# A change to a kernel

A Trainium2 kernel in raw Bass. Each change is traced through the code before it is run; then its result is given, and at the end why.

## The inputs

From the reference program:

~~~python
kernel_name = 'mk_seq_preln_d2_jaxref_r8_3b0ab9'
~~~

The reference program's inputs, by name, type and shape:

~~~text
L0_attn_x: float32 [8, 256, 256]
L0_attn_w_qkv: float32 [256, 768]
L0_attn_w_out: float32 [256, 256]
L0_attn_q_gamma: float32 [16]
L0_attn_k_gamma: float32 [16]
L0_ffn_router_w: float32 [16, 256]
L0_ffn_router_bias: float32 [16]
L0_ffn_Wu: float32 [16, 256, 128]
L0_ffn_Wg: float32 [16, 256, 128]
L0_ffn_Wd: float32 [16, 128, 256]
L0_ffn_Su: float32 [1, 256, 256]
L0_ffn_Sg: float32 [1, 256, 256]
L0_ffn_Sd: float32 [1, 256, 256]
L1_attn_w_q: float32 [256, 256]
L1_attn_w_kv: float32 [32, 256]
L1_attn_w_proj: float32 [256, 256]
L1_attn_b_proj: float32 [256]
L1_ffn_router_w: float32 [256, 32]
L1_ffn_router_bias: float32 [32]
L1_ffn_w_gate: float32 [32, 256, 128]
L1_ffn_w_up: float32 [32, 256, 128]
L1_ffn_w_down: float32 [32, 128, 256]
L1_ffn_sw_gate: float32 [256, 256]
L1_ffn_sw_up: float32 [256, 256]
L1_ffn_sw_down: float32 [256, 256]
~~~

## The kernel

This version passes the check below. Parts that the changes do not touch are left out, as marked.

~~~python
from contextlib import ExitStack, contextmanager
import concourse.bass as bass
from concourse import mybir
F32 = mybir.dt.float32
F32R = mybir.dt.float32r
I32 = mybir.dt.int32
ALU = mybir.AluOpType
ACT = mybir.ActivationFunctionType
AX_X = mybir.AxisListType.X
P = 128
H = 256
FC = H // P
B, N = 8, 256
T = B * N
NT = T // P
TB = N // P
NH, HD = 16, 16
PAIRS = NH // 2
STK = 4 * HD
TRI = N + P
HV = 32
HALF_HEADS = NH // 2
NEG = -1e30
LN_EPS = 1e-5
RMS_EPS = 1e-6
RSQRT_GUESS = float(0x5F3759DF)
NEWTON = 3
BLK = 512
NBLK = T // BLK
TPB = BLK // P
WCOLS = 2 * FC * P + H
BIG = 3.0e38
NPB = 3
EXPERTS = (16, 32)
# ... lines 35 to 41 stand in the diff
    return T * TOPK[layer] // P + EXPERTS[layer] - 1
PE_ORDER = ("t0 t1 t2 a0 t3 a1 t4 a2 t5 a3 t6 a4 h0 t7 a5 g0 g1 a6 g2 g3 a7 g4 g5 g6 g7".split(),
            "t0 t1 t2 a0 t3 a1 t4 g0 a2 t5 g1 a3 t6 g2 a4 h0 t7 a5 g3 a6 g4 a7 g5".split())
ACT_ORDER = ("e0 e1 e2 e3 e4 e5 o0 s0 e6 s1 c0 e7 c1 c3 c5 c7 o1".split(),
             "e0 e1 e2 s0 e3 s1 e4 c0 e5 c1 o0 e6 e7 c3 c4 o1".split())
DVE_ORDER = ("l0 n0 l1 c2 c4 c6".split(), "l0 l1 c2 n0 c5".split())
def ds(start, size):
    return bass.DynSlice(start, size)
class Chain:
    def __init__(self, sem, per_round):
        self.sem, self.per_round = sem, per_round
        self.base = self.n = 0
    def start(self, r):
        self.base, self.n = r * self.per_round, 0
    def inc(self, ins):
        ins.then_inc(self.sem, 1)
        self.n += 1
    def wait(self, eng):
        eng.wait_ge(self.sem, self.base + self.n)
    def end(self):
        assert self.n == self.per_round, (self.n, self.per_round)
def wait(eng, sem, value):
    if isinstance(value, int) and value <= 0:
        return
    eng.wait_ge(sem, value)
# ... lines 67 to 79 left out
def prepare(nc, env, plain, weights, rope, tri_dram, dram):
    ident, ident_r, mask_r, sel_head, half_neg = (
        env["ident"], env["ident_r"], env["mask_r"], env["sel_head"], env["half_neg"])
    rope_c, rope_s, gam_q, gam_k, tab_c, tab_s = rope
    half = HD // 2
    with semaphores(nc) as make_sem, ExitStack() as ctx:
# ... lines 86 to 89 left out
        empty = ctx.enter_context(nc.sbuf_tensor("setup_empty", [P, max(row_width(0), row_width(1))], F32))
# ... lines 91 to 93 left out
        loaded = [make_sem(f"weights_loaded{i}") for i in range(len(weights))]
# ... lines 95 to 107 left out
        def _(sp):
            for dst, src in plain:
                sp.dma_start(dst, src).then_inc(plain_loaded, 16)
            sp.dma_start(tri[:], tri_dram).then_inc(tri_loaded, 16)
            sp.wait_ge(empty_made, 1)
            for layer, E in enumerate(EXPERTS):
                for e in range(E):
                    sp.dma_start(dram[layer]["rows"][e * REGION:e * REGION + P], empty[:, 0:row_width(layer)]
                                 ).then_inc(emptied, 16)
            sp.wait_ge(plain_loaded, 16 * len(plain))
            sp.wait_ge(emptied, 16 * sum(EXPERTS))
        @block.gpsimd
        def _(pool):
            nc.gpsimd.memset(half_neg[:], -0.5)
            nc.gpsimd.memset(ident[:], 0.0)
            nc.gpsimd.memset(mask[:], 0.0)
            nc.gpsimd.memset(head[:], 1.0).then_inc(made, 1)
            pool.wait_ge(made, 1)
            nc.gpsimd.affine_select(out=ident[:], in_=ident[:], compare_op=ALU.not_equal, fill=1.0, base=0,
                                    pattern=[[-1, P]], channel_multiplier=1)
            nc.gpsimd.affine_select(out=mask[:], in_=mask[:], compare_op=ALU.is_ge, fill=NEG, base=0,
                                    pattern=[[-1, P]], channel_multiplier=1)
            nc.gpsimd.affine_select(out=head[:], in_=head[:], compare_op=ALU.is_ge, fill=0.0, base=0,
                                    pattern=[[-2, NH]], channel_multiplier=1).then_inc(made, 1)
            pool.wait_ge(made, 2)
            nc.gpsimd.affine_select(out=head[:], in_=head[:], compare_op=ALU.is_ge, fill=0.0, base=1,
# ... lines 134 to 140 stand in the diff
            for (dram, *_), raw, sem in zip(weights, raws, loaded):
                act.dma_start(raw[:], dram).then_inc(sem, 16)
            act.dma_start(cs[:, 0], rope_c.rearrange("(t p) d -> p t d", p=P)).then_inc(rope_loaded, 16)
            act.dma_start(cs[:, 1], rope_s.rearrange("(t p) d -> p t d", p=P)).then_inc(rope_loaded, 16)
            act.dma_start(gam[:, 0], gam_q.partition_broadcast(P)).then_inc(rope_loaded, 16)
            act.dma_start(gam[:, 1], gam_k.partition_broadcast(P)).then_inc(rope_loaded, 16)
            for (_, _, hi, _), raw, sem in zip(weights, raws, loaded):
                act.wait_ge(sem, 16)
                nc.scalar.activation(hi[:], raw[:], ACT.Copy).then_inc(hi_done, 1)
        @block.vector
        def _(dve):
            dve.wait_ge(made, 3)
            nc.vector.tensor_copy(ident_r[:], ident[:])
            nc.vector.tensor_copy(mask_r[:], mask[:])
# ... lines 155 to 157 left out
            nc.vector.tensor_copy(env["ones_r"][:], head_ones[:].to_broadcast([P, P]))
            dve.wait_ge(tri_loaded, 16)
            nc.vector.tensor_copy(env["tri_r"][:], tri[:])
            nc.vector.tensor_copy(sel_head[:], head[:].unsqueeze(2).to_broadcast([P, NH, P])).then_inc(rounded, 1)
            for i, ((_, _, hi, lo), raw, sem) in enumerate(zip(weights, raws, loaded)):
                dve.wait_ge(sem, 16)
                dve.wait_ge(hi_done, i + 1)
                nc.vector.tensor_tensor(lo[:], raw[:], hi[:].bitcast(F32), ALU.subtract).then_inc(lo_done, 1)
            dve.wait_ge(rope_loaded, 64)
            for t in range(TB):
                nc.vector.tensor_tensor(tab_c[:, t], gam[:], cs[:, 0, t].unsqueeze(1).to_broadcast([P, 2, HD]),
                                        ALU.mult)
                for a, b in ((0, half), (half, 0)):
                    last = nc.vector.tensor_tensor(
                        tab_s[:, t, :, a:a + half], gam[:, :, b:b + half],
                        cs[:, 1, t, a:a + half].unsqueeze(1).to_broadcast([P, 2, half]), ALU.mult)
# ... lines 174 to 177 left out
def attention(nc, env, layer, wts):
    x, ident, ident_r, mask_r, sel_head, half_neg = (
        env["x"], env["ident"], env["ident_r"], env["mask_r"], env["sel_head"], env["half_neg"])
# ... lines 181 to 202 left out
        names, before = turns, uses(start_turns, b) + uses(first_turns, b) + uses(turns, b) * (s - 1)
# ... lines 204 to 214 left out
    with semaphores(nc) as make_sem, ExitStack() as ctx:
        def sb(name, shape, dt=F32):
            return ctx.enter_context(nc.sbuf_tensor(pre + name, shape, dt))
        def pb(name, shape):
            return ctx.enter_context(nc.psum_tensor(pre + name, shape, F32))
        def sem(name):
            return make_sem(pre + name)
# ... lines 222 to 225 left out
        y = sb("y", [P, TB, H])
# ... lines 227 to 253 left out
        ring = pb("ring", [P, 4, 512])
# ... lines 255 to 315 left out
        def table(tab, t, which, heads, lo=0, hi=HD):
            k = which.stop - which.start
            return tab[:, t, which, lo:hi].unsqueeze(2).to_broadcast([P, k, heads, hi - lo])
        def copy_group(copy, p, i):
# ... lines 320 to 323 left out
            if is_key:
                at = first - PAIRS
                copy(kT[p][0:STK, at:at + count, 0, cols], src[0:STK])
                last = copy(kT[p][STK:P, at:at + count, 1, cols], src[STK:P])
# ... lines 328 to 344 left out
        def _(pe):
            def proj_transpose(s):
                pe.wait_ge(y_ready, s + 1)
                turn_free(pe, s - 1, "yT")
                for c in range(FC):
                    for t in range(TB):
                        last = nc.tensor.transpose(t_bank("yT")[:, c * N + t * P:c * N + (t + 1) * P],
                                                   y[:, t, c * P:(c + 1) * P], ident[:])
# ... lines 353 to 439 left out
            def attend(s, p, j):
# ... lines 441 to 448 left out
                for hh in range(2):
                    h = 2 * j + hh
                    pr, vh, row, col = probs[:, j % NPB, hh], h if multi else 0, HV * (h % 4), N * (h // 4 % 2)
                    nc.tensor.matmul(ps_av[row:row + HV, col:col + N], v[p][:, 0, vh], pr[:, 0:N],
                                     start=col == 0, stop=False, skip_group_check=True)
                    last = nc.tensor.matmul(ps_av[row:row + HV, col + P:col + N], v[p][:, 1, vh], pr[:, N:TRI],
                                            start=False, stop=True, skip_group_check=True)
                last.then_inc(av_ps, 1)
            def half_transpose(s, half, during):
                pe.wait_ge(av_out, 2 * s + half + 1)
                turn_free(pe, during, f"half{half}")
                for t in range(TB):
                    for g in range(2):
                        at = (2 * t + g) * P
                        last = nc.tensor.transpose(t_bank(f"half{half}")[:, at:at + P],
                                                   av_sb[half][:, g, t * P:(t + 1) * P], ident[:])
                last.then_inc(half_ps, 1)
            def out_transpose(s):
# ... lines 467 to 469 left out
                for c in range(FC):
                    for t in range(TB):
                        last = nc.tensor.transpose(
                            t_bank("oT")[:, c * N + t * P:c * N + (t + 1) * P],
                            o[:, t].rearrange("p h d -> p (h d)")[:, c * P:(c + 1) * P], ident[:])
                last.then_inc(oT_ps, 1)
            def out_project(s, qk_out):
                turn_done(pe, s + 1, "oT")
                pe.wait_ge(qn_done, qk_out)
                for t in range(TB):
                    n = 0
                    for c in range(FC):
                        for a, w in split_passes(oT_hi, oT_lo, wout_hi, wout_lo):
                            last = nc.tensor.matmul(ps_p[:, t * H:(t + 1) * H], a[:, c, t * P:(t + 1) * P],
# ... lines 484 to 619 left out
        def _(dve):
            def ln_stats(s):
                dve_ln.start(s)
                for t in range(TB):
                    last = nc.vector.bn_stats(stats[:, t], x[:, ds(TB * s + t, 1)].rearrange("p a n -> p (a n)"))
# ... lines 625 to 630 left out
            def y_lo(s):
                dve.wait_ge(yT_hi_done, s + 1)
                wait(dve, qk_ps, TB * s)
                nc.vector.tensor_tensor(yT_lo[:].rearrange("p c n -> p (c n)"), t_bank("yT")[:],
                                        yT_hi[:].rearrange("p c n -> p (c n)").bitcast(F32),
                                        ALU.subtract).then_inc(t_out[bank["yT"]], 1)
            def sum_squares(s, t):
# ... lines 638 to 640 left out
                nc.vector.tensor_reduce(ss[:, t], sq[:, t].rearrange("p (h d) -> p h d", d=HD), AX_X,
                                        ALU.add).then_inc(ss_done, 1)
            def rms_rstd(s):
# ... lines 644 to 648 left out
                dve_rs.inc(nc.vector.tensor_scalar(v_, ss[:].rearrange("p t h -> p (t h)"), 1.0 / HD, RMS_EPS,
                                                   ALU.mult, ALU.add))
                dve_rs.wait(dve)
                dve_rs.inc(nc.vector.tensor_scalar(g.bitcast(I32), v_.bitcast(I32), -0.5, RSQRT_GUESS,
                                                   ALU.mult, ALU.add))
                for _ in range(NEWTON):
                    dve_rs.wait(dve)
                    dve_rs.inc(nc.vector.scalar_tensor_tensor(step, g, -0.5, g, ALU.mult, ALU.mult))
                    dve_rs.wait(dve)
                    dve_rs.inc(nc.vector.tensor_tensor(step, step, v_, ALU.mult))
                    dve_rs.wait(dve)
                    dve_rs.inc(nc.vector.scalar_tensor_tensor(g, step, 1.5, g, ALU.add, ALU.mult))
                dve_rs.wait(dve)
                dve_rs.end()
            def norm_qk(s, p, t):
# ... lines 664 to 669 left out
                if multi:
                    ins = nc.vector.tensor_tensor(dst, src, rs[:, t].unsqueeze(2).to_broadcast([P, NH + NK, HD]),
                                                  ALU.mult)
# ... lines 673 to 676 left out
            def rotate(s, t):
# ... lines 678 to 682 left out
                for (src, which), (dst, _) in zip(rot_parts(qn, t), rot_parts(rot_c, t)):
                    last = nc.vector.tensor_tensor(dst, src, table(tab_c, t, which, src.shape[2]), ALU.mult)
                dve_rot.inc(last)
                for (src, which), (dst, _) in zip(rot_parts(qn, t), rot_parts(rot_s, t)):
                    for a, b in ((0, half), (half, 0)):
                        last = nc.vector.tensor_tensor(dst[:, :, :, a:a + half], src[:, :, :, b:b + half],
                                                       table(tab_s, t, which, src.shape[2], a, a + half), ALU.mult)
# ... lines 690 to 692 left out
                nc.vector.tensor_tensor(rotated[:, t], rot_c[:, t], rot_s[:, t], ALU.add).then_inc(rot_done, 1)
            def stack_los(s, t):
                dve.wait_ge(stack_hi, TB * s + t + 1)
                wait(dve, group_ps, NF * s)
                nc.vector.tensor_tensor(q_stack(t)[:, :, 2:4], q_part(rotated, t),
                                        q_stack(t)[:, :, 0:2].bitcast(F32), ALU.subtract)
                nc.vector.tensor_tensor(k_stack(t)[:, :, :, 1], k_part(rotated, t),
                                        k_stack(t)[:, :, :, 0].bitcast(F32), ALU.subtract).then_inc(stack_lo, 1)
# ... lines 701 to 705 left out
            def stack_maxima(s):
# ... lines 707 to 714 left out
                nc.vector.tensor_tensor(max_stack[:, :, :, 1], neg_max[:], max_stack[:, :, :, 0].bitcast(F32),
                                        ALU.subtract).then_inc(max_stacked, 1)
                dve_max.end()
            def norm_half(s, half):
# ... lines 719 to 727 left out
                nc.vector.tensor_tensor(o[:, :, hs], out[:, :, :, 0:HD],
                                        recip[:, half].unsqueeze(3).to_broadcast([P, TB, HALF_HEADS, HD]),
                                        ALU.mult).then_inc(t_out[bank[f"half{half}"]], 1)
            def out_lo(s):
                dve.wait_ge(oT_hi_done, s + 1)
                nc.vector.tensor_tensor(oT_lo[:].rearrange("p c n -> p (c n)"), t_bank("oT")[:],
                                        oT_hi[:].rearrange("p c n -> p (c n)").bitcast(F32),
                                        ALU.subtract).then_inc(t_out[bank["oT"]], 1)
            def out_add(s):
                tiles = x[:, ds(TB * s, TB)]
# ... lines 738 to 740 left out
                nc.vector.tensor_tensor(tiles, ps_p[:].rearrange("p (t n) -> p t n", t=TB), tiles,
                                        ALU.add).then_inc(out_added, 1)
# ... lines 743 to 783 left out
            for i in range(2):
                for hh, rows in ((0, slice(STK, P)), (1, slice(0, STK))):
                    for c in range(kT[i].shape[1]):
                        nc.vector.tensor_copy(kT[i][rows, c, hh], zero[rows].to_broadcast([STK, N]))
# ... lines 788 to 806 left out
        def _(pool):
            def ln_rstd(s):
# ... lines 809 to 812 left out
                pool_ln.inc(nc.gpsimd.tensor_scalar(var_eps[:], mv[:, :, 1], LN_EPS, None, ALU.add))
# ... lines 814 to 816 left out
            def ln_apply(s):
                pool.wait_ge(rstd_ready, s + 1)
                wait(pool, yT_ps, s)
                pool_ln.inc(nc.gpsimd.tensor_tensor(y[:], x[:, ds(TB * s, TB)],
                                                    mv[:, :, 0].unsqueeze(2).to_broadcast([P, TB, H]),
                                                    ALU.subtract))
                pool_ln.wait(pool)
                nc.gpsimd.tensor_tensor(y[:], y[:], rstd[:].unsqueeze(2).to_broadcast([P, TB, H]),
                                        ALU.mult).then_inc(y_ready, 1)
            def add_bias(s):
# ... lines 827 to 830 left out
                tiles = x[:, ds(TB * s, TB)]
                nc.gpsimd.tensor_tensor(tiles, tiles, bias[:].unsqueeze(1).to_broadcast([P, TB, H]),
                                        ALU.add).then_inc(bias_added, 1)
# ... lines 834 to 856 left out
def gates_top2(nc, dve, sb, ch, shifted, exp_done, logits, bias, gates, expo, chosen, E):
# ... lines 858 to 865 left out
    def step(ins):
        ch.inc(ins)
        ch.wait(dve)
    nc.vector.memset(biased[:, :, E:EP], BIG)
    ch.inc(nc.vector.tensor_tensor(biased[:, :, 0:E], logits,
                                   bias[:].unsqueeze(1).to_broadcast([P, NT, E]), ALU.add))
    step(nc.vector.tensor_reduce(lmax[:], logits, AX_X, ALU.max))
    nc.vector.tensor_tensor(expo[:], logits, bc(lmax[:]), ALU.subtract).then_inc(shifted, 1)
    for t in range(NT):
        last = nc.vector.max(top[:, t], biased[:, t, 0:E])
# ... lines 876 to 878 left out
        last = nc.vector.match_replace(replaced[:, t], in_to_replace=top[:, t], in_values=biased[:, t],
                                       imm_value=-BIG)
# ... lines 881 to 884 left out
    step(nc.vector.tensor_reduce(total[:], expo[:], AX_X, ALU.add))
    step(nc.vector.reciprocal(total[:], total[:]))
    step(nc.vector.tensor_tensor(expo[:], expo[:], bc(total[:]), ALU.mult))
    step(nc.vector.tensor_tensor(expo[:], expo[:], chosen, ALU.mult))
    step(nc.vector.tensor_reduce(total[:], expo[:], AX_X, ALU.add))
    step(nc.vector.reciprocal(total[:], total[:]))
    step(nc.vector.tensor_tensor(gates, expo[:], bc(total[:]), ALU.mult))
    yield
def gates_groups(nc, dve, sb, ch, sig_done, logits, bias, gates, scores, chosen, E):
# ... lines 894 to 908 left out
    def step(ins):
        ch.inc(ins)
        ch.wait(dve)
    dve.wait_ge(sig_done, 1)
    nc.vector.memset(group[:, :, G:], BIG)
    step(nc.vector.tensor_tensor(biased[:], scores[:], bias[:].unsqueeze(1).to_broadcast([P, NT, E]),
                                 ALU.add))
# ... lines 916 to 925 left out
    step(nc.vector.tensor_tensor(group[:, :, 0:G], first[:], second[:], ALU.add))
    for t in range(NT):
        last = nc.vector.max(top[:, t], group[:, t, 0:G])
# ... lines 929 to 931 left out
        last = nc.vector.match_replace(group_out[:, t], in_to_replace=top[:, t], in_values=group[:, t],
                                       imm_value=-BIG)
    step(last)
    step(nc.vector.tensor_tensor(group_on[:], group_out[:, :, 0:G], group[:, :, 0:G], ALU.not_equal))
    step(nc.vector.tensor_tensor(
        masked[:].rearrange("p t (g e) -> p (t g) e", e=EG),
        biased[:].rearrange("p t (g e) -> p (t g) e", e=EG),
        group_on[:].rearrange("p t g -> p (t g)").unsqueeze(2).to_broadcast([P, NT * G, EG]), ALU.mult))
    step(nc.vector.tensor_scalar(masked[:], masked[:], 0.0, None, ALU.add))
    for t in range(NT):
        last = nc.vector.max(top[:, t], masked[:, t])
    step(last)
    for t in range(NT):
        last = nc.vector.match_replace(replaced[:, t], in_to_replace=top[:, t], in_values=masked[:, t],
                                       imm_value=-BIG)
# ... lines 947 to 949 left out
    step(nc.vector.tensor_tensor(scores[:], scores[:], chosen, ALU.mult))
    step(nc.vector.tensor_reduce(total[:], scores[:], AX_X, ALU.add))
    step(nc.vector.reciprocal(total[:], total[:]))
    step(nc.vector.scalar_tensor_tensor(gates, scores[:], SCALE,
                                        total[:].unsqueeze(2).to_broadcast([P, NT, E]), ALU.mult, ALU.mult))
    yield
def dispatch(nc, env, layer, moe, dram):
    x, ident, half_neg, tab, wres = env["x"], env["ident"], env["half_neg"], env["tab"], env["wres"]
    tri_r, ones_r = env["tri_r"], env["ones_r"]
    const, bias, router = moe["const"], moe["router_bias"], moe["router"]
    rows, w_all, w_shared = dram["rows"], dram["experts"], dram["shared"]
    E, K, RW, NB = EXPERTS[layer], TOPK[layer], row_width(layer), block_count(layer)
    pre = f"d{layer}_"
    dest_base = const[:, 0:NT]
    region_base = const[:, NT:NT + E]
    expert_col = const[0:E, NT + E:NT + E + 1]
# ... lines 966 to 972 stand in the diff
            return ctx.enter_context(nc.sbuf_tensor(pre + name, shape, dt))
        def pb(name, shape):
            return ctx.enter_context(nc.psum_tensor(pre + name, shape, F32))
        def sem(name):
            return make_sem(pre + name)
        X = sb("rows", [P, NT, RW])
        xT = sb("xT", [P, FC, T])
        ws = sb("ws", [P, 2, WCOLS])
        stats = [sb(f"stats{i}", [P, TB, 6]) for i in range(2)]
        mv = [sb(f"mv{i}", [P, TB, 2]) for i in range(2)]
        var_eps = [sb(f"var_eps{i}", [P, TB]) for i in range(2)]
        rstd = [sb(f"rstd{i}", [P, TB]) for i in range(2)]
        scores = sb("scores", [P, NT, E])
        chosen_r = sb("chosen_r", [P, NT, E], F32R)
        order = [sb(f"order{i}", [P, NT, PAD + E]) for i in range(2)]
        place = sb("place", [P, NT, E])
        place_top = sb("place_top", [P, NT, 8])
        place_at = sb("place_at", [P, NT, 8], I32)
        count_i = sb("count_i", [E, 1], I32)
        blocks_i = sb("blocks_i", [E, 1], I32)
# ... lines 993 to 1002 stand in the diff
        hid = [sb(f"hid{i}", [P, BLK]) for i in range(2)]
        ps_a = [pb(f"ps_a{i}", [P, BLK]) for i in range(2)]
        ps_b = [pb(f"ps_b{i}", [P, BLK]) for i in range(2)]
        ps_d = pb("ps_d", [P, TPB, H])
        ps_l = pb("ps_l", [P, 512])
        ps_r = pb("ps_r", [P, 512])
        logits = ps_l[:, 0:NT * E].rearrange("p (t e) -> p t e", e=E)
        shared_loaded = sem("shared_loaded")
        wres_loaded = sem("wres_loaded")
        stats_done = sem("stats_done")
        var_ready = sem("var_ready")
        eps_done = sem("eps_done")
        rstd_ready = sem("rstd_ready")
        y_ready = sem("y_ready")
# ... lines 1017 to 1030 left out
        tab_done = sem("tab_done")
# ... lines 1032 to 1044 left out
        def _(sp):
            sp.dma_start(ws[:], w_shared.rearrange("h p n -> p h n")).then_inc(shared_loaded, 16)
            for q in range(4):
                part = slice(q * E // 4, (q + 1) * E // 4)
                sp.dma_start(wres[:, part], w_all[part].rearrange("e p n -> p e n")).then_inc(wres_loaded, 16)
            sp.wait_ge(wres_loaded, 64)
        @block.gpsimd
        def _(pool):
            for s in range(B):
# ... lines 1054 to 1057 left out
                nc.gpsimd.tensor_scalar(var_eps[p][:], mv[p][:, :, 1], LN_EPS, None, ALU.add).then_inc(eps_done, 1)
# ... lines 1059 to 1063 left out
            for t in range(NT):
                for k in range(K):
                    nc.gpsimd.indirect_dma_start(
                        out=rows[:, :], out_offset=bass.IndirectOffsetOnAxis(ap=place_at[:, t, k:k + 1], axis=0),
                        in_=X[:, t], in_offset=None).then_inc(scattered[t % 4], 16)
# ... lines 1069 to 1071 left out
        def _(pe):
            def transpose(s):
                pe.wait_ge(y_ready, s + 1)
                wait(pe, xT_done, s - 1)
                for c in range(FC):
                    for t in range(TB):
                        last = nc.tensor.transpose(ps_a[s % 2][:, c * N + t * P:c * N + (t + 1) * P],
                                                   X[:, TB * s + t, c * P:(c + 1) * P], ident[:])
                last.then_inc(yT_ps, 1)
            def project(s):
                pe.wait_ge(xT_done, s + 1)
                for t in range(TB * s, TB * s + TB):
                    for c in range(FC):
                        last = nc.tensor.matmul(ps_l[:, t * E:(t + 1) * E], xT[:, c, t * P:(t + 1) * P],
# ... lines 1086 to 1088 left out
            def up(i):
# ... lines 1090 to 1094 left out
                for at, ps, done in ((U1, ps_a[p], a_ps), (U2, ps_b[p], b_ps)):
                    for c in range(FC):
                        last = nc.tensor.matmul(ps[:], ws[:, half, 2 * c * P + at:2 * c * P + at + P],
                                                xT[:, c, tokens], start=c == 0, stop=c == FC - 1)
                    last.then_inc(done, 1)
            def down(i):
# ... lines 1101 to 1103 left out
                for q in range(TPB):
                    last = nc.tensor.matmul(ps_d[:, q], hid[p][:, q * P:(q + 1) * P], ws[:, half, D:D + H],
                                            start=q % 2 == 0, stop=True, skip_group_check=True)
                last.then_inc(down_ps, 1)
            def ranks():
                pe.wait_ge(chosen_done, 1)
                nc.tensor.matmul(ps_r[:, 0:NT * E], tri_r[:], chosen_r[:].rearrange("p t e -> p (t e)"),
                                 start=True, stop=False, skip_group_check=True)
                for t in range(NT - 1):
                    n = NT - 1 - t
                    last = nc.tensor.matmul(
                        ps_r[:, (t + 1) * E:NT * E].rearrange("p (t e) -> p t e", e=E), ones_r[:],
# ... lines 1116 to 1118 left out
                for t in range(NT):
                    last = nc.tensor.matmul(ps_l[0:E, 0:2], chosen_r[:, t], ones_r[:, 0:2], start=t == 0,
                                            stop=t == NT - 1, skip_group_check=True)
                last.then_inc(count_ps, 1)
            def table():
                pe.wait_ge(blocks_done, 1)
                nc.tensor.matmul(ps_l[0:E, 8:9], before, blocks[:], start=True, stop=True,
# ... lines 1126 to 1128 left out
                nc.tensor.matmul(ps_r[:, 0:3 * NB], ones[:], lists[:], start=True, stop=True,
# ... lines 1130 to 1161 left out
        def _(dve):
            def step(ins):
                chain.inc(ins)
                chain.wait(dve)
# ... lines 1166 to 1168 left out
                for t in range(TB):
                    last = nc.vector.bn_stats(stats[p][:, t], x[:, TB * s + t])
                last.then_inc(stats_done, 1)
                dve.wait_ge(stats_done, s + 1)
                passed(dve, waited_dve)
                for t in range(TB):
                    last = nc.vector.bn_aggr(mv[p][:, t], stats[p][:, t])
                last.then_inc(var_ready, 1)
            def apply(s):
                p = s % 2
                dve.wait_ge(rstd_ready, s + 1)
                for t in range(TB):
                    last = nc.vector.tensor_scalar(X[:, TB * s + t, 0:H], x[:, TB * s + t], mv[p][:, t, 0:1],
                                                   rstd[p][:, t:t + 1], ALU.subtract, ALU.mult)
# ... lines 1183 to 1189 stand in the diff
            statistics(1)
            apply(0)
            for s in range(B):
                if s + 1 < B:
                    apply(s + 1)
                if s + 2 < B:
                    statistics(s + 2)
# ... lines 1197 to 1203 stand in the diff
            else:
                steps = gates_groups(nc, dve, sb, chain, scored, logits, bias, gates, scores, chosen, E)
            next(steps)
            nc.vector.tensor_copy(chosen_r[:], chosen).then_inc(chosen_done, 1)
            dve.wait_ge(chosen_done, 1)
            next(steps)
            cur, shift = 0, 1
            while shift < E:
                a, b = order[cur], order[1 - cur]
                step(nc.vector.tensor_tensor(b[:, :, PAD:], a[:, :, PAD:], a[:, :, PAD - shift:PAD - shift + E],
                                             ALU.add))
                cur, shift = 1 - cur, 2 * shift
            nc.vector.tensor_tensor(dests, order[cur][:, :, PAD - 1:PAD - 1 + E],
                                    dest_base.unsqueeze(2).to_broadcast([P, NT, E]), ALU.add).then_inc(rows_done, 1)
            dve.wait_ge(rank_ps, 1)
            step(nc.vector.tensor_tensor(place[:], ps_r[:, 0:NT * E].rearrange("p (t e) -> p t e", e=E),
                                         region_base.unsqueeze(1).to_broadcast([P, NT, E]), ALU.add))
            step(nc.vector.tensor_tensor(place[:], place[:], chosen_f, ALU.mult))
            for t in range(NT):
                last = nc.vector.max(place_top[:, t], place[:, t])
# ... lines 1224 to 1230 stand in the diff
            dve.wait_ge(blocks_done, 1)
            dve.wait_ge(first_ps, 1)
# ... lines 1233 to 1248 stand in the diff
                dve.wait_ge(b_ps, i + 1)
                wait(dve, down_ps, i - 1)
                nc.vector.tensor_tensor(hid[p][:], ps_b[p][:], act_out[p][:], ALU.mult).then_inc(hid_done, 1)
                dve.wait_ge(down_ps, i + 1)
                wait(dve, added, i + 1 - NBLK)
                nc.vector.tensor_tensor(x[:, blk * TPB:(blk + 1) * TPB], ps_d[:], x[:, blk * TPB:(blk + 1) * TPB],
                                        ALU.add).then_inc(added, 1)
# ... lines 1256 to 1266 stand in the diff
            return ctx.enter_context(nc.sbuf_tensor(pre + name, shape, dt))
        def pb(name, shape):
# ... lines 1269 to 1281 stand in the diff
        ps_u = [pb(f"ps_u{i}", [P, 512]) for i in range(2)]
        ps_h = [pb(f"ps_h{i}", [P, 512]) for i in range(2)]
        ps_y = [pb(f"ps_y{i}", [P, 512]) for i in range(2)]
        x_loaded = [sem(f"x_loaded{i}") for i in range(NX)]
        x_ps = sem("x_ps")
        xT_done = sem("xT_done")
        u_ps = sem("u_ps")
        act_done = sem("act_done")
        hid_done = sem("hid_done")
        h_ps = sem("h_ps")
# ... lines 1292 to 1299 stand in the diff
        sums = Chain(sem("sums"), 1000)
        out_stored = sem("out_stored")
        block = ctx.enter_context(nc.Block())
        def loaded(eng, b):
            eng.wait_ge(x_loaded[b % NX], 16 * (b // NX + 1))
        @block.sync
# ... lines 1306 to 1314 stand in the diff
                wait(sp, summed, t - NC + 1)
                sp.dma_start(yk[t % NC][:], parts[t * P * K:(t + 1) * P * K].rearrange("(p k) n -> p (k n)", k=K)
                             ).then_inc(yk_loaded[t % NC], 16)
        @block.tensor
        def _(pe):
            def turn(b):
                loaded(pe, b)
                wait(pe, xT_done, b - 1)
                for c in range(FC):
                    last = nc.tensor.transpose(ps_x[b % 2][:, c * P:(c + 1) * P], xg[b % NX][:, c * P:(c + 1) * P],
                                               ident[:])
                last.then_inc(x_ps, 1)
            def up(b, e):
                pe.wait_ge(xT_done, b + 1)
                wait(pe, hid_done, b - 1)
                for c in range(FC):
                    last = nc.tensor.matmul(ps_u[b % 2][:, 0:2 * P], xT[b % 2][:, c * P:(c + 1) * P],
                                            wres[:, ds(e, 1), 2 * c * P:2 * (c + 1) * P].rearrange("p a n -> p (a n)"),
                                            start=c == 0, stop=c == FC - 1)
                last.then_inc(u_ps, 1)
            def turn_hidden(b):
                pe.wait_ge(hid_done, b + 1)
                wait(pe, hT_done, b - 1)
                nc.tensor.transpose(ps_h[b % 2][:, 0:P], hid[b % 2][:], ident[:]).then_inc(h_ps, 1)
            def down(b, e):
                pe.wait_ge(hT_done, b + 1)
                wait(pe, y_done, b - 1)
                nc.tensor.matmul(ps_y[b % 2][:, 0:H], hT[b % 2][:],
                                 wres[:, ds(e, 1), D:D + H].rearrange("p a n -> p (a n)"),
# ... lines 1344 to 1347 left out
            for i in range(NB + 2):
                if i < NB:
                    owner[i] = pe.value_load(tab[0:1, i:i + 1], min_val=0, max_val=E - 1)
                    up(i, owner[i])
                if i + 2 < NB:
                    turn(i + 2)
                if 0 < i <= NB:
# ... lines 1355 to 1358 left out
        def _(act):
            def keep_x(b):
                act.wait_ge(x_ps, b + 1)
                wait(act, u_ps, b - 1)
                nc.scalar.activation(xT[b % 2][:], ps_x[b % 2][:, 0:H], ACT.Copy).then_inc(xT_done, 1)
# ... lines 1364 to 1373 left out
            for i in range(NB + 1):
                if i < NB:
                    silu(i)
                if i + 2 < NB:
                    keep_x(i + 2)
                if i > 0:
                    keep_hidden(i - 1)
            if out is not None:
                result = out.rearrange("b (t p) n -> p (b t) n", p=P)
                for q in range(4):
                    tiles = slice(q * NT // 4, (q + 1) * NT // 4)
                    act.wait_ge(summed, (q + 1) * NT // 4)
                    act.dma_start(result[:, tiles], x[:, tiles]).then_inc(out_stored, 16)
                act.wait_ge(out_stored, 64)
        @block.vector
        def _(dve):
            def multiply(b):
                dve.wait_ge(act_done, b + 1)
                wait(dve, h_ps, b - 1)
                nc.vector.tensor_tensor(hid[b % 2][:], act_out[b % 2][:], ps_u[b % 2][:, P:2 * P],
# ... lines 1394 to 1402 stand in the diff
                    multiply(i)
                if i >= 2:
                    weigh(i - 2)
            sums.start(0)
            for t in range(NT):
                part = yk[t % NC]
                dve.wait_ge(yk_loaded[t % NC], 16 * (t // NC + 1))
                n = K * H // 2
                while n >= H:
                    sums.inc(nc.vector.tensor_tensor(part[:, 0:n], part[:, 0:n], part[:, n:2 * n], ALU.add))
                    sums.wait(dve)
                    n //= 2
                nc.vector.tensor_tensor(x[:, t], part[:, 0:H], x[:, t], ALU.add).then_inc(summed, 1)
# ... lines 1416 to 1442 stand in the diff
        def sb(name, shape, dt=F32, to=ctx):
            return to.enter_context(nc.sbuf_tensor(name, shape, dt))
# ... lines 1445 to 1455 stand in the diff
        plain = [(env["x"][:], a["x"].rearrange("b (t p) n -> p (b t) n", p=P))]
        moe = []
        for layer, E in enumerate(EXPERTS):
            cols = a[f"moe_const{layer}"].shape[1]
            m = {"router": sb(f"router{layer}", [P, FC, E]), "router_bias": sb(f"router_bias{layer}_sb", [P, E]),
                 "const": sb(f"moe_const{layer}_sb", [P, cols])}
            plain += [(m["router"][:], a[f"router{layer}"].rearrange("(c p) n -> p c n", p=P)),
                      (m["router_bias"][:], a[f"router_bias{layer}"].partition_broadcast(P)),
                      (m["const"][:], a[f"moe_const{layer}"])]
            moe.append(m)
        attn1, attn0 = ExitStack(), ExitStack()
        env["ident_r"] = sb("ident_r", [P, P], F32R, attn1)
        env["mask_r"] = sb("mask_r", [P, P], F32R, attn1)
        env["sel_head"] = sb("sel_head", [P, NH, P], F32R, attn1)
        wts, weights = [{}, {}], []
        wts[1]["bias"] = sb("bias", [P, H], F32, attn1)
        for layer, to in ((1, attn1), (0, attn0)):
# ... lines 1473 to 1475 left out
            for name, cols in (("qkv", 3 * H if layer == 0 else H + 2 * HD), ("out", H)):
# ... lines 1477 to 1483 left out
        prepare(nc, env, plain, weights, (a["rope_cos"], a["rope_sin"], a["q_gamma"], a["k_gamma"],
                                          wts[0]["tab_c"], wts[0]["tab_s"]), a["tri"], dram)
        for layer, E in enumerate(EXPERTS):
            attention(nc, env, layer, wts[layer])
            (attn0, attn1)[layer].close()
            with nc.sbuf_tensor(f"wres{layer}", [P, E, WCOLS], F32) as wres:
                env["wres"] = wres
                dispatch(nc, env, layer, moe[layer], dram[layer])
                expert_blocks(nc, env, layer, dram[layer], out if layer == 1 else None)
def position_tables():
    import numpy as np
    f = np.float32
    inv = (f(1.0) / f(10000.0) ** (np.arange(0, HD, 2, dtype=f) / f(HD))).astype(f)
    pos = np.arange(N, dtype=f)
    ang = (pos[:, None] * inv[None, :]).astype(f)
    ang = np.concatenate([ang, ang], -1)
    sign = np.concatenate([-np.ones(HD // 2, f), np.ones(HD // 2, f)])
    cos, sin = np.cos(ang).astype(f), (np.sin(ang) * sign).astype(f)
    base = ((np.arange(0, HD, 2, dtype=f) + f(0.4 * HD)) / f(1.4 * HD)).astype(f)
    power = ((pos - N // 2) / f(64)).astype(f)
    scale = (base[None, :] ** power[:, None]).astype(f)
    scale = np.concatenate([scale, scale], -1)
    both = np.stack([scale, (f(1.0) / scale).astype(f)], 1) * f(HD ** -0.5)
    return {"rope_cos": cos, "rope_sin": sin, "xpos_cos": (cos[:, None] * both).astype(f),
            "xpos_sin": (sin[:, None] * both).astype(f)}
def expert_layout(first, second, down):
    import numpy as np
    e = first.shape[0]
    up = np.stack([w.reshape(e, FC, P, P).transpose(0, 2, 1, 3) for w in (first, second)], 3)
    return np.ascontiguousarray(np.concatenate([up.reshape(e, P, 2 * FC * P), down], -1))
def shared_layout(first, second, down):
    import numpy as np
    def halves(w):
        return np.stack([w[:, :P], w[:, P:]])
    return expert_layout(halves(first), halves(second), down.reshape(2, P, H))
def place_constants(layer):
# ... lines 1520 to 1532 stand in the diff
           L1_attn_w_kv, L1_attn_w_proj, L1_attn_b_proj, L1_ffn_router_w, L1_ffn_router_bias, L1_ffn_w_gate,
           L1_ffn_w_up, L1_ffn_w_down, L1_ffn_sw_gate, L1_ffn_sw_up, L1_ffn_sw_down):
    import numpy as np
    import concourse.bacc as bacc
    from concourse import mybir as mb
    from concourse.bass_utils import run_bass_kernel_spmd
    g = np.asarray
    arrays = {
        "x": g(L0_attn_x), "qkv0": g(L0_attn_w_qkv), "out0": g(L0_attn_w_out),
        "q_gamma": g(L0_attn_q_gamma), "k_gamma": g(L0_attn_k_gamma),
        "router0": g(L0_ffn_router_w).T, "router_bias0": g(L0_ffn_router_bias),
        "experts0": expert_layout(g(L0_ffn_Wu), g(L0_ffn_Wg), g(L0_ffn_Wd)),
        "shared0": shared_layout(g(L0_ffn_Su)[0], g(L0_ffn_Sg)[0], g(L0_ffn_Sd)[0]),
        "qkv1": np.concatenate([g(L1_attn_w_q), g(L1_attn_w_kv)], 0).T, "out1": g(L1_attn_w_proj).T,
# ... lines 1547 to 1550 left out
        "tri": np.triu(np.ones((P, P), np.float32), 1),
    }
    arrays.update(position_tables())
    arrays = {k: np.ascontiguousarray(v) for k, v in arrays.items()}
    nc = bacc.Bacc("TRN2", target_bir_lowering=False, num_devices=1)
    a = {k: nc.dram_tensor("in_" + k, v.shape, mb.dt.from_np(v.dtype), kind="ExternalInput").ap()
         for k, v in arrays.items()}
    out = nc.dram_tensor("out_0", (B, N, H), mb.dt.float32, kind="ExternalOutput").ap()
# ... lines 1559 to 1561 left out
~~~

## The check

Each version is built for the chip and then run in the instruction-level simulator with its race detector on. The run must end, and the outputs must be finite and agree with the reference within bounds. A version can fail by a data race, a semaphore race, a deadlock, NaN or inf, wrong values, a read of memory that it has not written, or a refusal by the build. The simulator fills memory that was never written with NaN and refuses most reads of bytes that still belong to an earlier tile.

## Change 1, to the kernel above

~~~diff
--- before.py
+++ after.py
@@ -35,7 +35,7 @@
 TOPK = (2, 8)
 PAD = 16
 REGION = P + T
-NOWHERE = float(1 << 20)
+NOWHERE = 1 << 20
 def row_width(layer):
     return H + 2 * EXPERTS[layer]
 def block_count(layer):
@@ -134,7 +134,7 @@
                                     pattern=[[2, NH]], channel_multiplier=-1).then_inc(made, 1)
             nc.gpsimd.memset(empty[:], 0.0).then_inc(zeroed, 1)
             pool.wait_ge(zeroed, 1)
-            nc.gpsimd.memset(empty[:, H:].rearrange("p (e two) -> p e two", two=2)[:, :, 1], NOWHERE
+            nc.gpsimd.memset(empty[:, H:].rearrange("p (e two) -> p e two", two=2)[:, :, 1].bitcast(I32), NOWHERE
                              ).then_inc(empty_made, 1)
         @block.scalar
         def _(act):
@@ -966,7 +966,7 @@
     region_col = const[0:E, NT + E + 1:NT + E + 2]
     before = const[0:E, NT + E + 2:NT + E + 2 + E]
     block_row = const[0:E, NT + 2 * E + 2:NT + 2 * E + 2 + NB]
-    slot_col, repeats = const[:, NT + 2 * E + 2 + NB:NT + 2 * E + 3 + NB], env["repeats"]
+    pair_col = const[0:E, NT + 2 * E + 2 + NB:NT + 2 * E + 3 + NB]
     U1, U2, D = 0, P, 4 * P
     with semaphores(nc) as make_sem, ExitStack() as ctx:
         def sb(name, shape, dt=F32):
@@ -993,10 +993,10 @@
         blocks = sb("blocks", [E, 1])
         first_block = sb("first_block", [E, 1])
         end_block = sb("end_block", [E, 1])
-        last_start = sb("last_start", [E, 1])
+        last_row = sb("last_row", [E, 1])
         owned = sb("owned", [E, NB])
         start = sb("start", [E, NB])
-        again = sb("again", [E, NB])
+        pair_at = sb("pair_at", [E, NB])
         lists = sb("lists", [E, 3 * NB])
         ones = sb("ones", [E, P])
         act_out = [sb(f"act_out{i}", [P, BLK]) for i in range(2)]
@@ -1183,7 +1183,6 @@
                 last.then_inc(y_ready, 1)
             chain.start(0)
             nc.vector.memset(ones[:], 1.0)
-            nc.vector.memset(repeats[:, :, 0], 0.0)
             for o in order:
                 step(nc.vector.memset(o[:, :, 0:PAD], 0.0))
             statistics(0)
@@ -1197,7 +1196,7 @@
             dve.wait_ge(l_ps, B)
             chosen = order[0][:, :, PAD:PAD + E]
             gates = X[:, :, H:RW].rearrange("p t (e two) -> p t e two", two=2)[:, :, :, 0]
-            dests = X[:, :, H:RW].rearrange("p t (e two) -> p t e two", two=2)[:, :, :, 1]
+            dests = X[:, :, H:RW].rearrange("p t (e two) -> p t e two", two=2)[:, :, :, 1].bitcast(I32)
             chosen_f = chosen_r[:].bitcast(F32)
             if layer == 0:
                 steps = gates_top2(nc, dve, sb, chain, shifted, scored, logits, bias, gates, scores, chosen, E)
@@ -1224,7 +1223,7 @@
             step(last)
             nc.vector.tensor_copy(place_at[:], place_top[:]).then_inc(placed, 1)
             dve.wait_ge(count_ps, 1)
-            nc.vector.tensor_scalar(last_start[:], ps_l[0:E, 0:1], -float(P), None, ALU.add)
+            nc.vector.tensor_scalar(last_row[:], ps_l[0:E, 0:1], region_col, -float(P), ALU.add, ALU.add)
             step(nc.vector.tensor_scalar(count_i[:], ps_l[0:E, 0:1], float(P - 1), None, ALU.add))
             step(nc.vector.tensor_scalar(blocks_i[:], count_i[:], 7, None, ALU.logical_shift_right))
             nc.vector.tensor_copy(blocks[:], blocks_i[:]).then_inc(blocks_done, 1)
@@ -1233,16 +1232,15 @@
             step(nc.vector.tensor_copy(first_block[:], ps_l[0:E, 8:9]))
             step(nc.vector.tensor_tensor(end_block[:], first_block[:], blocks[:], ALU.add))
             step(nc.vector.tensor_scalar(owned[:], block_row, first_block[:], None, ALU.is_ge))
-            nc.vector.tensor_scalar(start[:], block_row, first_block[:], float(P), ALU.subtract, ALU.mult)
+            nc.vector.tensor_scalar(start[:], block_row, first_block[:], -float(P), ALU.subtract, ALU.mult)
             step(nc.vector.scalar_tensor_tensor(owned[:], block_row, end_block[:], owned[:], ALU.is_lt, ALU.mult))
-            nc.vector.tensor_scalar(again[:], start[:], last_start[:], 0.0, ALU.subtract, ALU.max)
-            step(nc.vector.tensor_scalar(start[:], start[:], last_start[:], region_col, ALU.min, ALU.add))
+            step(nc.vector.tensor_scalar(start[:], start[:], last_row[:], None, ALU.add))
+            step(nc.vector.tensor_scalar(pair_at[:], start[:], float(RW // 2), pair_col, ALU.mult, ALU.add))
             nc.vector.tensor_scalar(lists[:, 0:NB], owned[:], expert_col, None, ALU.mult)
-            nc.vector.tensor_tensor(lists[:, 2 * NB:3 * NB], owned[:], again[:], ALU.mult)
+            nc.vector.tensor_tensor(lists[:, 2 * NB:3 * NB], owned[:], pair_at[:], ALU.mult)
             nc.vector.tensor_tensor(lists[:, NB:2 * NB], owned[:], start[:], ALU.mult).then_inc(lists_done, 1)
             dve.wait_ge(tab_ps, 1)
-            nc.vector.tensor_scalar(repeats[:, 0:NB, 1], ps_r[:, 2 * NB:3 * NB], slot_col, NOWHERE, ALU.is_gt, ALU.mult)
-            nc.vector.tensor_copy(tab[0:1, 0:2 * NB], ps_r[0:1, 0:2 * NB]).then_inc(tab_done, 1)
+            nc.vector.tensor_copy(tab[0:1, 0:3 * NB], ps_r[0:1, 0:3 * NB]).then_inc(tab_done, 1)
             for i in range(NU):
                 p, blk = i % 2, i % NBLK
                 dve.wait_ge(act_done, i + 1)
@@ -1256,11 +1254,12 @@
             dve.wait_ge(added, NU)
             dve.wait_ge(tab_done, 1)
 def expert_blocks(nc, env, layer, dram, out=None):
-    x, ident, tab, repeats, wres = env["x"], env["ident"], env["tab"], env["repeats"], env["wres"]
+    x, ident, tab, wres = env["x"], env["ident"], env["tab"], env["wres"]
     rows, parts = dram["rows"], dram["parts"]
     E, K, RW, NB = EXPERTS[layer], TOPK[layer], row_width(layer), block_count(layer)
     NX, NY, NC = 6, 4, 3
     D = 4 * P
+    pairs = rows.rearrange("r (q two) -> (r q) two", two=2)
     pre = f"e{layer}_"
     with semaphores(nc) as make_sem, ExitStack() as ctx:
         def sb(name, shape, dt=F32):
@@ -1269,13 +1268,12 @@
             return ctx.enter_context(nc.psum_tensor(pre + name, shape, F32))
         def sem(name):
             return make_sem(pre + name)
-        xg = [sb(f"xg{i}", [P, RW]) for i in range(NX)]
+        xg = [sb(f"xg{i}", [P, H]) for i in range(NX)]
+        pair = [sb(f"pair{i}", [P, 2]) for i in range(NY)]
         xT = [sb(f"xT{i}", [P, H]) for i in range(2)]
         act_out = [sb(f"act_out{i}", [P, P]) for i in range(2)]
         hid = [sb(f"hid{i}", [P, P]) for i in range(2)]
         hT = [sb(f"hT{i}", [P, P]) for i in range(2)]
-        gate = [sb(f"gate{i}", [P, 2]) for i in range(NY)]
-        dest = [sb(f"dest{i}", [P, 1], I32) for i in range(NY)]
         y = [sb(f"y{i}", [P, H]) for i in range(NY)]
         yk = [sb(f"yk{i}", [P, K * H]) for i in range(NC)]
         ps_x = [pb(f"ps_x{i}", [P, 512]) for i in range(2)]
@@ -1292,8 +1290,7 @@
         hT_done = sem("hT_done")
         y_ps = sem("y_ps")
         y_done = sem("y_done")
-        gated = sem("gated")
-        picked = sem("picked")
+        pair_loaded = [sem(f"pair_loaded{i}") for i in range(NY)]
         stored = [sem(f"stored{i}") for i in range(NY)]
         yk_loaded = [sem(f"yk_loaded{i}") for i in range(NC)]
         summed = sem("summed")
@@ -1306,9 +1303,13 @@
         def _(sp):
             for b in range(NB):
                 wait(sp, x_ps, b - NX + 1)
-                wait(sp, picked, b - NX + 1)
                 row = sp.value_load(tab[0:1, NB + b:NB + b + 1], min_val=0, max_val=E * REGION - P)
-                sp.dma_start(xg[b % NX][:], rows[ds(row, P)]).then_inc(x_loaded[b % NX], 16)
+                sp.dma_start(xg[b % NX][:], rows[ds(row, P), 0:H]).then_inc(x_loaded[b % NX], 16)
+                wait(sp, stored[b % NY], 16 * (b // NY))
+                at = sp.value_load(tab[0:1, 2 * NB + b:2 * NB + b + 1], min_val=0,
+                                   max_val=(E * REGION - P) * (RW // 2) + H // 2 + E - 1)
+                sp.dma_start(pair[b % NY][:], pairs[ds(at, P * (RW // 2))].rearrange("(p r) two -> p r two", p=P)[:, 0]
+                             ).then_inc(pair_loaded[b % NY], 16)
             for i in range(NY):
                 sp.wait_ge(stored[i], 16 * len(range(i, NB, NY)))
             for t in range(NT):
@@ -1394,9 +1395,9 @@
                                         ALU.mult).then_inc(hid_done, 1)
             def weigh(b):
                 dve.wait_ge(y_ps, b + 1)
-                dve.wait_ge(picked, b + 1)
+                dve.wait_ge(pair_loaded[b % NY], 16 * (b // NY + 1))
                 wait(dve, stored[b % NY], 16 * (b // NY))
-                nc.vector.tensor_scalar(y[b % NY][:], ps_y[b % 2][:, 0:H], gate[b % NY][:, 0:1], None,
+                nc.vector.tensor_scalar(y[b % NY][:], ps_y[b % 2][:, 0:H], pair[b % NY][:, 0:1], None,
                                         ALU.mult).then_inc(y_done, 1)
             for i in range(NB + 2):
                 if i < NB:
@@ -1416,27 +1417,13 @@
             dve.wait_ge(summed, NT)
         @block.gpsimd
         def _(pool):
-            def pick(b):
-                loaded(pool, b)
-                wait(pool, stored[b % NY], 16 * (b // NY))
-                e = pool.value_load(tab[0:1, b:b + 1], min_val=0, max_val=E - 1)
-                pair = xg[b % NX][:, H:RW].rearrange("p (e two) -> p e two", two=2)
-                nc.gpsimd.tensor_tensor(gate[b % NY][:], pair[:, ds(e, 1)].rearrange("p a two -> p (a two)"),
-                                        repeats[:, b], ALU.add).then_inc(gated, 1)
-                pool.wait_ge(gated, b + 1)
-                nc.gpsimd.tensor_copy(dest[b % NY][:], gate[b % NY][:, 1:2]).then_inc(picked, 1)
             def scatter(b):
                 pool.wait_ge(y_done, b + 1)
-                pool.wait_ge(picked, b + 1)
                 nc.gpsimd.indirect_dma_start(
-                    out=parts[:, :], out_offset=bass.IndirectOffsetOnAxis(ap=dest[b % NY][:, 0:1], axis=0),
+                    out=parts[:, :], out_offset=bass.IndirectOffsetOnAxis(ap=pair[b % NY][:, 1:2].bitcast(I32), axis=0),
                     in_=y[b % NY][:], in_offset=None, bounds_check=T * K - 1, oob_is_err=False
                 ).then_inc(stored[b % NY], 16)
-            pick(0)
-            pick(1)
             for b in range(NB):
-                if b + 2 < NB:
-                    pick(b + 2)
                 scatter(b)
 def layers(nc, a, out):
     with ExitStack() as ctx:
@@ -1445,11 +1432,10 @@
         env = {
             "x": sb("x", [P, NT, H]), "ident": sb("ident", [P, P]), "half_neg": sb("half_neg", [P, 1]),
             "tri_r": sb("tri_r", [P, P], F32R), "ones_r": sb("ones_r", [P, P], F32R),
-            "tab": sb("tab", [1, 2 * max(block_count(layer) for layer in range(2))], I32),
-            "repeats": sb("repeats", [P, max(block_count(layer) for layer in range(2)), 2]),
+            "tab": sb("tab", [1, 3 * max(block_count(layer) for layer in range(2))], I32),
         }
         dram = [{
-            "rows": nc.dram_tensor(f"rows{layer}", (E * REGION, row_width(layer)), F32).ap(),
+            "rows": nc.dram_tensor(f"rows{layer}", (E * REGION + 1, row_width(layer)), F32).ap(),
             "parts": nc.dram_tensor(f"parts{layer}", (T * TOPK[layer], H), F32).ap(),
             "experts": a[f"experts{layer}"], "shared": a[f"shared{layer}"],
         } for layer, E in enumerate(EXPERTS)]
@@ -1520,13 +1506,13 @@
     import numpy as np
     E, K, NB = EXPERTS[layer], TOPK[layer], block_count(layer)
     c = np.zeros((P, NT + 2 * E + 3 + NB), np.float32)
+    c[:E, NT + 2 * E + 2 + NB] = H // 2 + np.arange(E)
     c[:, 0:NT] = (np.arange(NT)[None] * P + np.arange(P)[:, None]) * K
     c[:, NT:NT + E] = np.arange(E)[None] * REGION + P
     c[:E, NT + E] = np.arange(E)
     c[:E, NT + E + 1] = np.arange(E) * REGION + P
     c[:E, NT + E + 2:NT + 2 * E + 2] = np.triu(np.ones((E, E)), 1)
     c[:, NT + 2 * E + 2:NT + 2 * E + 2 + NB] = np.arange(NB)[None]
-    c[:, NT + 2 * E + 2 + NB] = np.arange(P)
     return c
 def kernel(L0_attn_x, L0_attn_w_qkv, L0_attn_w_out, L0_attn_q_gamma, L0_attn_k_gamma, L0_ffn_router_w,
            L0_ffn_router_bias, L0_ffn_Wu, L0_ffn_Wg, L0_ffn_Wd, L0_ffn_Su, L0_ffn_Sg, L0_ffn_Sd, L1_attn_w_q,
~~~

### Trace

1. Hunks in order.
- `NOWHERE` becomes the integer 1<<20; the odd columns of `empty[:, H:]` are memset through an I32 view.
- `slot_col, repeats` go; `pair_col` is a [E,1] constant column.
- `last_start`, `again` become `last_row`, `pair_at`; the `repeats` memset goes; `dests` becomes an I32 view of X.
- `last_row` = count + region_col - P; `start` = -P*(block - first) + last_row; `pair_at` = start*RW/2 + pair_col; lists column group 2 holds owned*pair_at; `tab` holds 3*NB values.
- `expert_blocks`: `xg` shrinks to H columns, `gate`/`dest` become `pair`, `gated`/`picked` become `pair_loaded[NY]`; SP adds a second load; `weigh` and `scatter` read `pair`; `pick` goes.
- `rows` gains one DRAM row; `place_constants` writes H//2+e.

2. Are the block starts right? `region_col` is e*REGION+128, with REGION = 2176. With count 300, `last_row` = base+172, and the three blocks start at base+172, base+44 and base-84. They cover base-84..base+299 with no overlap. The rows below base lie in the 128 empty rows, and the lowest possible start is base-127. `repeats` is not needed for owned blocks.

3. Are the pad rows skipped for an owned block? SP writes `rows[e*REGION:e*REGION+P]` from `empty`, whose odd columns past H hold int 1048576 and whose even ones hold 0.0. The pair for expert e there is (0.0, 1048576). `bounds_check=T*K - 1` is 4095 or 16383, with `oob_is_err=False`, so these are skipped.

4. Are dests stored correctly? DVE adds `order` and `dest_base` and writes I32. Its ALU is fp32, and the values are at most 16384, hence exact. The X rows are moved as bytes by the scatter, and the transposes read columns 0:H only. `place_at` is unaffected.

5. Is `pair_at` exact? Layer 1: RW = 320, start at most 32*2176-128 = 69504, times 160 = 11120640, plus 159. That is below 2^24 = 16777216. One nonzero term per column enters the ones matmul. ps_r needs 3*159 = 477 columns of 512, and `tab` is sized 3*159. The constant column NT+2E+2+NB is not overwritten by the later `block_row` line, which ends one before it.

6. Is the pair load in bounds? The slice ends at most at 11120799+128*160 = 11141279 pairs; `rows` now has (69632+1)*160 = 11141280. It fits, which explains the extra row. Only `[:, 0]` of each group is read, so the extra row is never read. The 8-byte run per partition is slow but legal, and dim 0 is the partition.

7. Reuse of `pair`: SP waits `stored[b % NY]` for 16*(b//NY), e.g. b=4 waits 16, so scatter 0 has completed. Scatter 0 followed `y_done`, hence weigh(0) has read the gate. `weigh` waits `pair_loaded`, and the Pool waits `y_done`, so the offset read is ordered through DVE. Only one load is in flight per `pair_loaded` semaphore. No race appears here.

8. Removed `picked` waits: `xg` was read by `pick` and by PE. Only PE is left, and `wait(sp, x_ps, b - NX + 1)` closes it.

9. Could the new SP wait lock? At b=4 SP has issued x 0..4 and waits for scatter 0. PE at i=1 runs turn(3), then down(0), while weigh(0) sits at DVE i=2 behind multiply(2), which needs x 2. Nothing needs x 5. In general weigh(b-4) needs x up to b-1, already issued. No cycle is found.

10. DVE neighbours: `start` is written without a chain step, but the following `step` on `owned` is a later DVE instruction and is waited for; the second `step` then covers the `last_row` add and the third covers `pair_at`. `last_row` precedes two steps. Each tensor_scalar has one PSUM or SBUF stream with [E,1] scalars, which is legal.

11. What happens in a block that no expert owns? NB = T*K/P + E - 1: layer 0 gives 32+15 = 47, layer 1 128+31 = 159. The real number is the sum of ceil(count/128). It reaches NB only if the remainders are nearly all 1; ordinary routing leaves several trailing blocks over, roughly 7 of 47. For them `owned` is 0 in every row, so all three lists are 0 and `tab` gives owner 0, row 0 and at 0.

12. Follow such a block. x comes from rows 0..127 of region 0's pad, all 0.0. The pair load takes `pairs[ds(0, 128*144)]`, group element 0: columns 0 and 1 of each pad row, not H and H+1. An owned block gets H//2+e inside `pair_at`, but the multiplication by `owned` removes that offset too. Columns 0 and 1 of `empty` come from `memset(empty[:], 0.0)`, so gate = 0.0 and the index bits are 0. The deleted `pick` sliced H:RW at e=0 and met NOWHERE there.

13. Consequence: index 0 passes the 4095 bound. `weigh` gives y = ps_y*0.0 = 0, and all 128 partitions scatter zeros into `parts[0]`. That row belongs to token 0's first chosen expert (dest_base 0, prefix 0). Its owned block ran earlier. Unowned blocks come last, at b near NB-1, and SP waits for every `stored` before reading `parts`. So the gated contribution of one expert to token 0 is replaced by 0 in layer 0, and again in layer 1. The layer 0 loss also enters layer 1 attention for batch 0.

14. Could this be met first as a race? Consecutive trailing scatters write the same DRAM row with nothing ordering them, and each one repeats an index inside itself. The Trainium skill's DMA page asks for unique indices within one scatter. All writers of zeros carry the same bytes. The legitimate scatters already go out unordered over `parts[:, :]`, so a detector judging by that whole pattern would also flag the passing version. A report based on actual rows remains possible.

15. Weighing: block starts, exactness, bounds, slot reuse and waits all close. The fault is the zero `at` of unowned blocks, which is met whenever the block total is below NB. The values stay finite. The forecast is wrong values at token 0 and what depends on it, with a DRAM race report as the lesser possibility.

Verdict before the run: it gives wrong values (chance of passing: 6 in 100).

### Result

The version failed with a data race.

~~~text
RaceCondition: Single-core race (core 0)
WRITE(parts0) without proper synchronization with prior op WRITE(parts0) that updates e0_stored2 to 176, but this WRITE only waited on e0_stored2 >= 160 since its last clear or decrement (65 increments before that are not counted). Both are SDMA packets (numbered per (queue, engine) ring, over the whole run, in the order their producers registered them): prior is packets on SWDGE queue 0 (qPoolDynamic) engines 0,1,2,3,4,5,6,7,8,9,10,11,12,13,14,15 (#74 on engine 0); current is packets on SWDGE queue 0 (qPoolDynamic) engines 0,1,2,3,4,5,6,7,8,9,10,11,12,13,14,15 (#75 on engine 0): the two DMAs  [cut]
Prior Instruction I-7795 :  PL DMACopy out=[dt.float32@parts0_set:[[256, 4096], [1, 256]]] in=[dt.float32@e0_y2_set:[[256, 128], [1, 256]], dt.int32@e0_pair2_set+1:[[2, 128], [1, 1]], R[Pool_val_4095_7793]] queue=qPoolDynamic mode=Copy oob_is_err=False cce_op=AluOpType.bypass single_packet=False ant_dge_precooked=False  update:S[e0_stored2]+=16
Current Instruction I-7799 :  PL DMACopy out=[dt.float32@parts0_set:[[256, 4096], [1, 256]]] in=[dt.float32@e0_y3_set:[[256, 128], [1, 256]], dt.int32@e0_pair3_set+1:[[2, 128], [1, 1]], R[Pool_val_4095_7797]] queue=qPoolDynamic mode=Copy oob_is_err=False cce_op=AluOpType.bypass single_packet=False ant_dge_precooked=False  update:S[e0_stored3]+=16
~~~

## Trying a fix

Steps 11 to 13 found the fault; step 14 foresaw this form. Prior `e0_stored2` 176 = 16*11 is block 42; `e0_stored3` makes the current write block 43, which waited only for 160, block 38. Both likely unowned, hitting `parts0` row 0. The message is cut.

~~~diff
--- before.py
+++ after.py
@@ -1241,5 +1241,7 @@
             nc.vector.tensor_tensor(lists[:, NB:2 * NB], owned[:], start[:], ALU.mult).then_inc(lists_done, 1)
             dve.wait_ge(tab_ps, 1)
-            nc.vector.tensor_copy(tab[0:1, 0:3 * NB], ps_r[0:1, 0:3 * NB]).then_inc(tab_done, 1)
+            nc.vector.tensor_copy(tab[0:1, 0:2 * NB], ps_r[0:1, 0:2 * NB])
+            nc.vector.tensor_scalar(tab[0:1, 2 * NB:3 * NB], ps_r[0:1, 2 * NB:3 * NB], float(H // 2), None,
+                                    ALU.add).then_inc(tab_done, 1)
             for i in range(NU):
                 p, blk = i % 2, i % NBLK
@@ -1507,5 +1509,5 @@
     E, K, NB = EXPERTS[layer], TOPK[layer], block_count(layer)
     c = np.zeros((P, NT + 2 * E + 3 + NB), np.float32)
-    c[:E, NT + 2 * E + 2 + NB] = H // 2 + np.arange(E)
+    c[:E, NT + 2 * E + 2 + NB] = np.arange(E)
     c[:, 0:NT] = (np.arange(NT)[None] * P + np.arange(P)[:, None]) * K
     c[:, NT:NT + E] = np.arange(E)[None] * REGION + P
~~~

The column offset `H // 2` is now added after the multiplication by `owned`, so an unowned block loads (0.0, 1048576) from columns H and H+1, and its scatter is skipped. Owned blocks keep the same address; every sum stays below 2^24. No space or semaphore count changes, and `tab_done` follows the later DVE write. The remaining risk is a fault in layer 1 or the final values, which the race hid. Chance of passing: 87 in 100.

The patched version passed the check.

The run confirms that adding `float(H // 2)` after the mask clears the race and brings the outputs within the bounds; the patched version was not run on a chip. It cures the fault: an unowned block's index is now out of bounds, so its write is dropped. It adds no wait and gives up only a single `tensor_copy` for all of `tab`. Neither of its two hunks was tested alone.

## Why change 1 failed

Two DMA writes to the same bytes need a completion wait between them; the rule comes from the message and the Trainium skill's DMA page. `scatter` never supplied one between neighbouring blocks. Before the change, distinct real destinations and the skipped index made it unnecessary.

A chip would be harmed: the racing writes carry equal zeros, but by the code's arithmetic zeros also land on token 0's real row.

The trace in hindsight. Step 14 has the reported race, "nothing ordering them", but leaves it only a possibility because "the legitimate scatters already go out unordered over `parts[:, :]`". That only excluded a detector that judges by whole pattern. With actual rows, real destinations are distinct and 1048576 is skipped, while the unowned blocks all hit row 0.

Step 15 ranked wrong values first, although step 14 had asked whether a race could be met first. By step 11 several trailing blocks are left over in ordinary routing. `scatter` has only `pool.wait_ge(y_done, b + 1)`, and the stored wait concerns block b-4. The missing order is met inside the run, before any output is compared.

Step 11's "only if the remainders are nearly all 1" is false: the block total reaches NB when the remainders, counted from 1 to 128, add up to 128, as sixteen remainders of 8 do in layer 0. Any other routing still leaves blocks over. Step 9's place for `down(0)` at PE i=1 is not printed, and `range(NB + 2)` points to i=2, after `turn(4)`. Then `weigh(b-4)` needs x up to b, not b-1; SP issues x b before its `stored` wait, so the conclusion of no cycle stands, and the patched version ran to its end with these waits. Wrong values from the failing version were not run to the comparison.

To carry over. When an address offset moves into a quantity that is masked to zero for unused blocks, compute what the zero address reads. If several unused blocks then write one valid row with no wait between them, expect the race report before the wrong values.
